# A change to a kernel

A Trainium2 kernel in raw Bass. Each change is traced through the code before it is run; then its result is given, and at the end why.

## The inputs

From the reference program:

~~~python
kernel_name = 'mk_audio_tower_d1_tok_audfeat1024_r4_bd32a4'
~~~

The reference program's inputs, by name, type and shape:

~~~text
x: float32 [16, 375, 256]
L0_tok_W: float32 [512, 256]
L0_tok_b: float32 [256]
L0_ffn_sim_matrix: float32 [256, 8]
L0_ffn_gates: float32 [8]
L0_ffn_q_proj: float32 [8, 256, 128]
L0_ffn_k_proj: float32 [8, 256, 128]
L0_ffn_v_proj: float32 [8, 256, 128]
L0_ffn_o_proj: float32 [8, 128, 256]
~~~

## The kernel

This version passes the check below. Parts that the changes do not touch are left out, as marked.

~~~python
import math
from contextlib import ExitStack
import concourse.bass as bass
from concourse import mybir
P = 128
ALU = mybir.AluOpType
ACT = mybir.ActivationFunctionType
F32 = mybir.dt.float32
F16 = mybir.dt.float16
AX_X = mybir.AxisListType.X
X_SCALE = 2.0 ** 6
LN_SCALE = 2.0 ** 11
# ... lines 13 to 20 left out
def audio_tower_kernel(nc, x, tok_w, tok_b, sim_matrix, gates, q_proj, k_proj, v_proj, o_proj, out):
    B, T1, C = x.shape
    T = T1 - 1
    E, _, D = q_proj.shape
    NT = -(-T // P)
    TP = NT * P
    LAST = T - (NT - 1) * P
    NC = C // P
# ... lines 29 to 33 left out
    PT_BLOCKS = NT + (NT - 1) * (NT - 1)
    PW = S_OFF[-1] + TP
    SCORE_SCALE = 1.0 / (Q_SCALE * Q_SCALE * math.sqrt(D))
    LOG_P = math.log(P_SCALE)
    with ExitStack() as ctx:
        def sb(name, shape, dt=F32):
            return ctx.enter_context(nc.sbuf_tensor(name, shape, dt))
        def sem(name):
            return ctx.enter_context(nc.semaphore(name))
        h = sb("h", [P, B, NT, C])
        w_qkv = sb("w_qkv", [P, 2, 3, NC, E, D], F16)
        w_o = sb("w_o", [P, 2, E * C], F16)
        w_tok = sb("w_tok", [P, 2, NC, C], F16)
        w_sim = sb("w_sim", [P, NC, 2, E], F16)
        ident = sb("ident", [P, P])
        ident16 = sb("ident16", [P, P], F16)
# ... lines 50 to 54 left out
        log_p = sb("log_p", [P, 1])
        region_a = sb("region_a", [P, 2 * NT * TP + PW])
        region_b = sb("region_b", [P, 4 * NT * C])
        region_c = sb("region_c", [P, 2 * E * C])
        def part(region, start, *dims):
            flat = region[:, start:start + math.prod(dims)]
            names = "abcd"[:len(dims)]
            sizes = {k: n for k, n in zip(names[1:], dims[1:])}
            return flat.rearrange(f"p ({' '.join(names)}) -> p {' '.join(names)}", **sizes)
        xinT = sb("xinT", [P, 2, 2, NC, TP], F16)
# ... lines 65 to 69 left out
        xs = [part(region_b, n * NT * C, NC, NT, P) for n in (0, 1)]
        xhl = [sb(f"xhl{n}", [P, 2, NC, NT, P], F16) for n in (1, 2)]
        xh_sum = sb("xh_sum", [P, NT, C + 2], F16)
        sum_column = sb("sum_column", [P, NT])
# ... lines 74 to 81 stand in the diff
        weighted = [region_b[:, 2 * E * P:3 * E * P].rearrange("p (e t) -> p e t", e=E),
                    region_c[:, 3 * E * P:4 * E * P].rearrange("p (e t) -> p e t", e=E)]
        logit_parts = sb("logit_parts", [P, NT, 2 * E])
        lg = sb("lg", [P, 10, NT, E])
        cmp = sb("cmp", [P, 4, NT, E * E])
        row3 = sb("row3", [P, 6, NT])
        mask16 = sb("mask16", [P, NT, P], F16)
        maskT = sb("maskT", [E, TP], F16)
        mask_all = sb("mask_all", [P, E, TP], F16)
        route_w = sb("route_w", [P, B, NT, E])
        xm = sb("xm", [P, E, 2 * NC, TP], F16)
        weighted_hl = [[xm[:, :, 2 * k + p, 0:P] for p in range(2)] for k in range(NT - 1)]
        qT = sb("qT", [P, 2, TP], F16)
        kT = sb("kT", [P, 2, TP], F16)
        vT = sb("vT", [P, 2, TP], F16)
        v_tok = sb("v_tok", [P, 2, NT, D], F16)
        scores = region_a[:, 2 * NT * TP:2 * NT * TP + PW]
# ... lines 99 to 102 left out
        exp2_hl = sb("exp2_hl", [P, 2, PT_BLOCKS * P], F16)
# ... lines 104 to 106 left out
        pT = sb("pT", [P, 2, PT_BLOCKS * P], F16)
        aoT = sb("aoT", [P, 2, TP], F16)
        aoT_last = sb("aoT_last", [P, 2, TP], F16)
        out_w = sb("out_w", [P, NT, E])
        out_w_last = sb("out_w_last", [P, NT, E])
        prod = part(region_c, 0, 2, E // 2, C)
        prod_sum = part(region_c, E * C, 3, C)
# ... lines 114 to 120 left out
        stage_o = part(region_c, 0, 2, E * C // 2)
        stage_tok = part(region_b, E * C, 2, NC, C)
# ... lines 123 to 126 left out
        RR = 32 + B
# ... lines 128 to 132 left out
        read_hl = exp2[:, C:C + C // 2].bitcast(F16)
        pick32 = exp2[:, 4 * P + NC * RR:4 * P + NC * RR + B]
        pick = sb("pick", [P, B, 1], F16)
# ... lines 136 to 138 left out
        d_mask = nc.dram_tensor("d_mask", [B, E * TP], F16, kind="Internal").ap()
        bank = [ctx.enter_context(nc.psum_tensor(f"bank{i}", [P, 512], F32)) for i in range(8)]
        qkv_bank = [bank[0], bank[1], bank[5]]
        out_bank = [bank[2], bank[3]]
        work = [bank[4], bank[7]]
        turn = [bank[6], bank[7]]
# ... lines 145 to 150 left out
        def as16(b, n):
            return b[:, 0:n // 2].bitcast(F16)
# ... lines 153 to 201 left out
        s_dots_done = sem("dots_done")
        s_cos_ready = sem("cos_ready")
        s_exp1_hi = sem("exp1_hi")
# ... lines 205 to 210 stand in the diff
        s_h2_ready = sem("h2_ready")
        s_stats2 = sem("stats2")
        s_moments2 = sem("moments2")
# ... lines 214 to 237 left out
        s_v_done = sem("v_done")
# ... lines 239 to 282 left out
        s_passed = sem("passed")
# ... lines 284 to 301 left out
        def early(m):
            return isinstance(m, int) and m == 0
        def final(b):
            return isinstance(b, int) and b == B - 1
# ... lines 306 to 317 left out
        SLOT = (0, 2, 1)
        LAST_TRIP = B - 3
        def by_trip(b):
            return not isinstance(b, int) or b <= LAST_TRIP
        def later(b):
# ... lines 323 to 328 stand in the diff
            if by_queue(f):
                engine.wait_ge(s_T2_moved, 32 * (f - 1))
            else:
# ... lines 332 to 335 left out
        def _(sp):
            def load_tiles(b):
                sp.dma_start(h[:, b, 0:NT - 1, :],
                             x[b, 1:1 + (NT - 1) * P, :].rearrange("(t p) c -> p t c", p=P)).then_inc(s_x_loaded[b], 16)
                first = 1 + (NT - 1) * P
# ... lines 341 to 344 left out
                sp.dma_start(h[0:SPLIT, b, NT - 1, :], x[b, first:first + SPLIT, :]).then_inc(s_x_loaded[b], 16)
            def load_token_weights(g, done):
                sp.dma_start(stage_tok[:, g, :, :],
                             tok_w[g * C:(g + 1) * C, :].rearrange("(c p) n -> p c n", c=NC)).then_inc(done, 16)
# ... lines 349 to 368 left out
            def first_rows_around(g):
# ... lines 370 to 372 left out
                sp.dma_start_transpose(xT[0][:, :, :, :].rearrange("p a c (t q) -> p (a c t) q", q=P),
# ... lines 374 to 425 left out
            load_weights(4)
            load_tiles(13)
            load_weights(5)
# ... lines 429 to 434 stand in the diff
                    sp.wait_ge(s_pv_done, n).then_inc(s_passed, 1)
                for p in range(2):
                    if p == 1:
# ... lines 438 to 440 left out
            def second_rows_around(f):
                for p, done in enumerate((s_hi2, s_lo2)):
                    sp.wait_ge(done, f + 1).then_inc(s_passed, 1)
# ... lines 444 to 446 left out
                    sp.dma_start_transpose(xT[1][:, p, :, :].rearrange("p c (t q) -> p (c t) q", q=P),
                                           xhl[1][:, p, :, :, :].rearrange("p c t q -> p (c t q)")).then_inc(s_T2_moved, 16)
            def store(n, t):
# ... lines 450 to 452 left out
                if t == NT - 1:
                    sp.dma_start(out[n, t * P + SPLIT:T, :], h[SPLIT:LAST, n, t, :]).then_inc(s_stored, 16)
            def last_stores(n):
# ... lines 456 to 458 left out
                for half in range(2):
                    cols = slice(half * C // 2, (half + 1) * C // 2)
                    sp.wait_ge(s_last_ready, 2 + half).then_inc(s_passed, 1)
                    sp.dma_start(out[n, 2 * P:2 * P + SPLIT, cols], h[0:SPLIT, n, 2, cols]).then_inc(s_stored, 16)
            def route_around():
# ... lines 464 to 466 left out
                sp.wait_ge(s_route_stored, 16).then_inc(s_passed, 1)
                sp.wait_ge(s_lo1, B).then_inc(s_passed, 1)
                sp.wait_ge(s_lo2, B).then_inc(s_passed, 1)
# ... lines 470 to 475 stand in the diff
                    load_output_weights()
                    mask_around(f)
                if f is not None and not early(m):
                    second_rows_around(f)
                if g is not None:
                    norms_out(g)
                    norms_in(g)
                if f is not None and not early(m):
                    mask_around(f)
                if m is not None and by_trip(m):
                    values_out(m)
                if g is not None:
                    first_rows_around(g)
                if m is not None and by_trip(m):
# ... lines 490 to 494 left out
                elif n is not None:
# ... lines 496 to 500 left out
        def _(pool):
# ... lines 502 to 507 left out
            g.tensor_copy(ident16[:, :], ident[:, :]).then_inc(s_consts, 1)
# ... lines 509 to 511 left out
            for n, first in enumerate((0, 32)):
                g.affine_select(out=pick32[:, :], in_=pick32[:, :], compare_op=ALU.not_equal,
                                fill=X_SCALE * W_SCALE / R_SCALE, base=-first, pattern=[[-1, B]],
# ... lines 515 to 517 left out
            g.memset(p_half[:, :], 0.5)
            g.memset(m_half[:, :], -0.5)
            g.memset(log_p[:, :], LOG_P)
            g.memset(causal[:, :], 0.0)
# ... lines 522 to 528 stand in the diff
            g.affine_select(out=causal[:, TP - P:TP], in_=causal[:, TP - P:TP], compare_op=ALU.is_ge, fill=MASKED,
                            base=0, pattern=[[-1, P]], channel_multiplier=1)
            g.affine_select(out=sum_column[:, NT - 1:NT], in_=sum_column[:, NT - 1:NT], compare_op=ALU.is_ge,
                            fill=0.0, base=LAST - 1, pattern=[[0, 1]], channel_multiplier=-1).then_inc(s_setup_pool, 1)
# ... lines 533 to 560 left out
            def row_scales(b):
# ... lines 562 to 570 left out
                if later(b):
                    pool.wait_ge(s_cos_ready, NT * b).then_inc(s_passed, 1)
                    pool.wait_ge(s_exp1_hi, NT * b).then_inc(s_passed, 1)
# ... lines 574 to 586 left out
            def low_1(b):
                pool.wait_ge(s_hi1, 2 * b + 1).then_inc(s_passed, 1)
                if later(b):
                    pool.wait_ge(s_att_done, NT * b).then_inc(s_passed, 1)
                g.tensor_tensor(xhl[0][:, 1, :, :, :], xs[0][:, :, :, :], xhl[0][:, 0, :, :, :],
                                ALU.subtract).then_inc(s_lo1, 1)
            def route_weights(b):
                at = [0]
                per = 6
                def after(ins):
                    ins.then_inc(s_weigh_pool, 1)
                    at[0] += 1
                    pool.wait_ge(s_weigh_pool, per * b + at[0]).then_inc(s_passed, 1)
# ... lines 600 to 611 left out
                assert at[0] == per
# ... lines 613 to 641 left out
            def low_probs(n):
                if final(n):
                    pool.wait_ge(s_pT_lo_turned, n - 1 - LAST_TRIP).then_inc(s_passed, 1)
                elif later(n):
                    pool.wait_ge(s_pT_moved, 32 * n).then_inc(s_passed, 1)
                for i in range(NT):
                    pool.wait_ge(s_exp2_hi, NT * n + i + 1).then_inc(s_passed, 1)
                    full = exp2[:, S_OFF[i]:S_OFF[i] + KEYS[i]].rearrange("p (j q) -> p j q", q=P)
                    done = g.tensor_tensor(probs_tile(1, i), full, probs_tile(0, i), ALU.subtract)
                done.then_inc(s_exp2_lo, 1)
            def step(i, g1, f, m, n):
                if n is not None and not final(n):
                    low_probs(n)
                    if by_trip(n):
                        values_low(n)
                if f is not None and not early(m):
                    norm_rows(1, f, LN_SCALE ** 4, NORM_EPS * NORM_EPS)
                if g1 is not None:
                    norm_rows(0, g1, 1.0, 1e-38)
                    row_scales(g1)
                if f is not None:
                    route_weights(f)
                if early(m):
# ... lines 665 to 671 left out
                elif n is not None:
                    sum_products(n, 0)
                    if g1 is not None:
# ... lines 675 to 677 left out
                if n is not None and not final(n):
# ... lines 679 to 699 left out
        def _(act):
            a = nc.scalar
            first = 1 + (NT - 1) * P
            act.wait_ge(s_zeroed, 1)
            act.dma_start(h[0:SPLIT, 0, NT - 1, :], x[0, first:first + SPLIT, :]).then_inc(s_x_loaded[0], 16)
            act.dma_start(h[SPLIT:LAST, 0, NT - 1, :], x[0, first + SPLIT:T1, :]).then_inc(s_x_ends[0], 16)
# ... lines 706 to 709 left out
            def split_in(b):
                par = b % 2
                for c in range(NC):
                    act.wait_ge(s_in_turned, NC * b + c + 1)
                    if c == 0 and (not isinstance(b, int) or b >= 2):
# ... lines 715 to 730 left out
            def high_1(b):
                act.wait_ge(s_xs1, NT * (b + 1))
                if later(b):
                    act.wait_ge(s_att_done, NT * b)
# ... lines 735 to 737 left out
            def high_2(b):
# ... lines 739 to 741 left out
                elif later(b):
                    act.wait_ge(s_turned2_hi, b)
                a.activation(xhl[1][:, 0, :, :, :], xs[1][:, :, :, :], ACT.Copy).then_inc(s_hi2, 1)
            def head_high(dst, src, done, count, ready, waits, scale):
                act.wait_ge(done, count)
                for q, v in waits:
                    act.wait_ge(q, v)
                a.activation(dst[:, 0, 0:T], src[:, 0:T], ACT.Copy, scale=scale).then_inc(ready, 1)
            qkv_out = 1.0 / (LN_SCALE * W_SCALE) * Q_SCALE
            def turned_rows(f):
# ... lines 752 to 754 left out
                a.activation(xT[0][:, 0, :, :].rearrange("p c t -> p (c t)"), as16(turn[0], NC * TP),
                             ACT.Copy).then_inc(s_T1, 1)
                act.wait_ge(s_turned1, 2 * f + 2)
                a.activation(xT[0][:, 1, :, :].rearrange("p c t -> p (c t)"), as16(turn[1], NC * TP),
                             ACT.Copy).then_inc(s_T1, 1)
            def exp_cosines(f, tiles=range(NT)):
                for t in tiles:
                    act.wait_ge(s_cos_ready, NT * f + t + 1)
                    if t == 0 and later(f):
                        act.wait_ge(s_exp1_lo, NT * f)
# ... lines 765 to 773 stand in the diff
                act.wait_ge(s_res_bias1, f + 1)
                if later(f):
                    act.wait_ge(s_h2_ready, NT * f)
                for t in range(NT):
                    a.activation(hx[:, t, :], h[:, f, t, :], ACT.Identity, bias=small[0][:, 9, t:t + 1],
                                 scale=small[0][:, 8, t:t + 1]).then_inc(s_hx_ready, 1)
            def turned_rows_2(f):
# ... lines 781 to 783 left out
                a.activation(xT[1][:, 0, :, :].rearrange("p c t -> p (c t)"), as16(turn[0], NC * TP),
                             ACT.Copy).then_inc(s_T2_hi, 1)
            def turned_mask(f):
# ... lines 787 to 789 left out
                a.activation(maskT[:, :], as16(turn[1] if later(f) else turn[0], TP)[0:E, :], ACT.Copy).then_inc(s_mask_row, 1)
            def route_exp(f):
                act.wait_ge(s_weigh_pool, 6 * f + 4)
                a.activation(lg[:, 7, :, :], lg[:, 6, :, :], ACT.Exp).then_inc(s_route_exp, 1)
            def exp_scores(n, i):
                act.wait_ge(s_scores_out, NT * n + i + 1)
                a.activation(neg_max[:, i:i + 1], row_max[:, i:i + 1], ACT.Identity, bias=log_p[:, :],
                             scale=-SCORE_SCALE).then_inc(s_negmax_ready, 1)
                act.wait_ge(s_negmax_ready, NT * n + i + 1)
                if i == 0:
                    if final(n):
                        act.wait_ge(s_pT_lo_turned, n - 1 - LAST_TRIP)
                    elif later(n):
# ... lines 803 to 806 left out
                sl = slice(S_OFF[i], S_OFF[i] + KEYS[i])
                a.activation(exp2[:, sl], scores[:, sl], ACT.Exp, bias=neg_max[:, i:i + 1],
                             scale=SCORE_SCALE, accum_out=sum2[:, i:i + 1]).then_inc(s_exp2_full, 1)
                a.activation(probs_tile(0, i), scores[:, sl].rearrange("p (j q) -> p j q", q=P), ACT.Exp,
                             bias=neg_max[:, i:i + 1], scale=SCORE_SCALE).then_inc(s_exp2_hi, 1)
# ... lines 812 to 820 left out
            def values_out(m):
                act.wait_ge(s_v_done, m + 1)
                if later(m):
                    act.wait_ge(s_v_blocks, m)
                a.activation(v_out[:, 0:T], qkv_bank[2][:, 0:T], ACT.Copy, scale=qkv_out).then_inc(s_v_hi, 1)
            def turned_values(n):
# ... lines 827 to 829 left out
                a.activation(v_tok[:, :, :, :].rearrange("p a t d -> p (a t d)"),
                             as16(turn[0], 2 * NT * D), ACT.Copy).then_inc(s_v_tok_ready, 1)
# ... lines 832 to 836 left out
            def turned_probs(n):
                act.wait_ge(s_pT_hi_turned, n - LAST_TRIP)
                act.wait_ge(s_pv_done, n)
                a.activation(pT[:, 0, :], as16(turn[1], PT_BLOCKS * P), ACT.Copy).then_inc(s_pT_hi, 1)
            def step(i, g1, f, m, n):
                def scale_pairs(lo, hi, n=n):
                    for p in range(lo, hi) if n is not None else ():
# ... lines 844 to 849 left out
                        elif q == 0 and final(n):
                            act.wait_ge(s_tile_summed, 2 * NT * n - (3 if t == 0 else 1))
                        elif q == 0 and later(n):
# ... lines 853 to 855 left out
                def high_v():
                    head_high(vT, qkv_bank[2], s_v_done, LAST_TRIP + 1 + E * (m - LAST_TRIP), s_v_hi,
# ... lines 858 to 861 left out
                if early(m):
# ... lines 863 to 875 left out
                if f is not None:
                    rest_of_residual(f)
                    exp_cosines(f)
                if n is not None:
                    if not final(n):
                        for i in range(NT):
                            exp_scores(n, i)
                        if by_trip(n):
# ... lines 884 to 887 left out
                        if f is not None:
# ... lines 889 to 891 left out
                    else:
# ... lines 893 to 900 left out
                        act.dma_start(out[n, (NT - 1) * P + SPLIT:T, :],
                                      h[SPLIT:LAST, n, NT - 1, :]).then_inc(s_stored, 16)
                        return
                if m is not None:
                    head_high(qT, qkv_bank[0], s_q_done, m + 1, s_q_hi,
                              [(s_scores_done, NT * m)] if later(m) else [], qkv_out)
                if f is not None and n is not None:
                    scale_pairs(0, 4)
                    turned_mask(f)
                    if by_trip(m):
# ... lines 911 to 916 left out
                    if g1 is not None:
                        high_1(g1)
                    scale_pairs(7, PAIRS)
                    if by_trip(m):
# ... lines 921 to 925 left out
                if m is not None:
# ... lines 927 to 959 left out
            a.activation(unused[:, :], log_p[:, :], ACT.Exp)
# ... lines 961 to 964 left out
            a.activation(gate_tmp[:, 1, :], gate_tmp[:, 0, :], ACT.Exp, scale=-1.0).then_inc(s_router_act, 1)
# ... lines 966 to 983 left out
            a.activation(unused[:, :], log_p[:, :], ACT.Exp)
# ... lines 985 to 998 left out
        def _(dve):
# ... lines 1000 to 1002 left out
            for w in work:
                v.memset(w[:, T:TP], 0.0).then_inc(s_pad_zeroed, 1)
# ... lines 1005 to 1021 left out
            def read_columns():
                dve.wait_ge(s_zeroed, 4)
                dve.wait_ge(s_setup_pe, 1)
                for at in (0, 32):
                    v.tensor_copy(read_xT[:, :, at:at + B],
# ... lines 1027 to 1042 left out
            def output_weights_low(k):
                sl = slice(k * (E * C // 2), (k + 1) * (E * C // 2))
# ... lines 1045 to 1066 left out
            def norm_stats(n, b, sums=True, tiles=range(NT)):
# ... lines 1068 to 1071 left out
                for k, t in enumerate(tiles):
# ... lines 1073 to 1086 left out
            def head_low(dst, src, hi, count, ready, scale):
                dve.wait_ge(hi, count)
                v.scalar_tensor_tensor(dst[:, 1, 0:T], src[:, 0:T], scale, dst[:, 0, 0:T],
# ... lines 1090 to 1118 left out
            def last_sum(n, t, half, lo, hi):
                w, at = last_width(t), t - 1 + half
                dve.wait_ge(s_last_done, at + 1)
                v.scalar_tensor_tensor(h[0:w, n, t, lo:hi], sum_bank[at][0:w, 0:hi - lo], inv_sum2[0:w, t:t + 1],
                                       h[0:w, n, t, lo:hi], ALU.mult, ALU.add).then_inc(s_last_ready, 1)
            def route(b):
                at = [0]
                def after(ins):
                    ins.then_inc(s_route_dve, 1)
                    at[0] += 1
                    dve.wait_ge(s_route_dve, RP * b + at[0])
                L, M = lg[:, 2, :, :], lg[:, 3, :, :]
# ... lines 1131 to 1134 left out
                v.tensor_copy(logit_parts[:, :, :].rearrange("p t e -> p (t e)"),
                              turn[0][:, 0:NT * 2 * E]).then_inc(s_logits_out, 1)
# ... lines 1137 to 1144 left out
                v.tensor_scalar(M, L, 0.0, None, ALU.is_gt)
# ... lines 1146 to 1148 left out
                v.tensor_reduce(row3[:, 0, :], M, AX_X, ALU.max)
# ... lines 1150 to 1161 left out
                v.tensor_tensor(mask16[:, :, 0:E], lg[:, 0, :, :], M, ALU.add).then_inc(s_mask_ready, 1)
                v.tensor_tensor(lg[:, 8, :, :], lg[:, 0, :, :], M, ALU.add).then_inc(s_mask_ready, 1)
                assert at[0] == RP
            def mask_tokens(b, e):
                if e % (E // 2) == 0:
                    dve.wait_ge(s_mask_loaded[e // (E // 2)], 16 * (b + 1))
                if e == 0:
# ... lines 1169 to 1174 stand in the diff
                                mask_all[:, e, 0:T].unsqueeze(1).broadcast_to([P, 2 * NC, T]),
                                ALU.mult).then_inc(s_xm_ready, 1)
            def cosines(f, t):
                if t == 0:
# ... lines 1179 to 1181 left out
                if t == 0 and later(f):
                    dve.wait_ge(s_exp1_hi, NT * f)
                v.scalar_tensor_tensor(cosine[:, t, t * P:TP].rearrange("p (a b) -> p a b", a=NT - t),
                                       rnorm_row[:, :].rearrange("p (b a) -> p a b", a=NT)[:, t:NT, :],
                                       small[0][:, 7, t:t + 1],
                                       work[t % 2][:, t * P:TP].rearrange("p (a b) -> p a b", a=NT - t),
                                       ALU.min, ALU.mult).then_inc(s_cos_ready, 1)
            def exp_low(f, t):
# ... lines 1190 to 1203 stand in the diff
                    rows = P if t < NT - 1 else LAST
                    dve.wait_ge(s_att_done, NT * f + k + 1)
                    v.reciprocal(inv_sum1[0:rows, t:t + 1], banks[t][0:rows, C:C + 1]).then_inc(s_sum1_i, 1)
# ... lines 1207 to 1216 left out
            def low_2(f):
# ... lines 1218 to 1220 left out
                elif later(f):
# ... lines 1222 to 1224 left out
            def turned_low_2(f):
                dve.wait_ge(s_turned2_lo, f + 1)
                v.tensor_copy(xT[1][:, 1, :, :].rearrange("p c t -> p (c t)"),
                              as16(turn[1], NC * TP)).then_inc(s_T2_lo, 1)
# ... lines 1229 to 1249 left out
            def last_values(n):
                dve.wait_ge(s_v_turned, n - LAST_TRIP)
                dve.wait_ge(s_pv_done, n)
                v.tensor_copy(v_tok[:, :, :, :].rearrange("p a t d -> p (a t d)"),
                              as16(bank[4], 2 * NT * D)).then_inc(s_v_tok_ready, 1)
# ... lines 1255 to 1262 left out
            def turned_probs_low(n):
                dve.wait_ge(s_pT_lo_turned, n - LAST_TRIP)
                dve.wait_ge(s_pv_done, n)
                v.tensor_copy(pT[:, 1, :], as16(turn[0], PT_BLOCKS * P)).then_inc(s_pT_lo, 1)
            def step(i, g1, f, m, n):
                def pairs(a, b):
                    if n is not None:
                        for p in range(a, b):
                            add_pair(n, p)
                def F(fn, *a):
                    if f is not None:
                        fn(f, *a)
                if early(m):
# ... lines 1276 to 1281 left out
                    v.memset(v_out[:, T:TP], 0.0)
# ... lines 1283 to 1297 left out
                if n is not None and f is not None:
# ... lines 1299 to 1301 left out
                    cosines(f, 2)
                    exp_low(f, 0)
                    exp_low(f, 1)
# ... lines 1305 to 1311 stand in the diff
                    residual(f)
                    if g1 is not None:
                        norm_stats(0, g1)
# ... lines 1315 to 1325 left out
                    if by_trip(m):
# ... lines 1327 to 1331 left out
                    if g1 is not None:
# ... lines 1333 to 1335 left out
                    if g1 is not None:
# ... lines 1337 to 1343 left out
                    if by_trip(m):
# ... lines 1345 to 1420 left out
            exp_lower(0)
# ... lines 1422 to 1443 left out
            exp_lower(1)
# ... lines 1445 to 1455 left out
        def _(pe):
            t_ = nc.tensor
            def turn_in(b):
                pe.wait_ge(s_x_loaded[b], 32)
                pe.wait_ge(s_x_ends[ends_of(b)], 16)
                for c in range(NC):
                    if b > 1:
                        pe.wait_ge(s_in_lo, NC * (b - 1 if b > 2 else 0) + c + 1)
                    for t in range(NT):
                        last = t_.transpose(turned_in(b)[c][:, t * P:(t + 1) * P], h[:, b, t, c * P:(c + 1) * P], ident[:, :])
                    last.then_inc(s_in_turned, 1)
            def projected(t):
                return bank[t // 2][:, (t % 2) * C:(t % 2 + 1) * C]
            def project_tile(b, t):
                for c in range(NC):
                    for xp, wp in ((0, 0), (0, 1), (1, 0)):
                        t_.matmul(projected(t), xinT[:, b % 2, xp, c, t * P:(t + 1) * P], w_tok[:, wp, c, :],
                                  start=(c == 0 and xp == 0 and wp == 0), stop=False, skip_group_check=True)
            def add_row(b, t):
                last = t_.matmul(projected(t), pick[:, b, :].broadcast_to([P, P]), read_hl[:, :], start=False, stop=True,
                                 skip_group_check=True)
                if t == NT - 2:
                    last.then_inc(s_tok_first, 1)
                if t == NT - 1:
                    last.then_inc(s_tok_done, 1)
# ... lines 1481 to 1490 left out
            for k in range(WARM):
                t_.matmul(bank[6][:, 0:P], mask16[:, 0, :], mask16[:, 0, :], start=True, stop=True)
# ... lines 1493 to 1496 left out
            for c in range(NC):
                last = t_.transpose(bank[4][:, c * B:(c + 1) * B], read_x[:, c * P:(c + 1) * P], ident[0:B, 0:B])
            last.then_inc(s_setup_pe, 1)
            for k in range(FILL):
                t_.matmul(bank[6][:, 0:P], mask16[:, 0, :], mask16[:, 0, :], start=True, stop=True)
            pe.wait_ge(s_tok_read, 16)
            pe.wait_ge(s_setup_dve, 2)
            for c in range(NC):
                last = t_.matmul(bank[4][0:RR, 0:C], read_xT[:, c, :], stage_tok[:, 1, c, :],
                                 start=(c == 0), stop=(c == NC - 1))
            last.then_inc(s_setup_pe, 1)
# ... lines 1508 to 1519 left out
            def turn_rows(n, b, part, dst, done):
                for c in range(NC):
                    for t in range(NT):
                        last = t_.transpose(as16(dst, NC * TP)[:, c * TP + t * P:c * TP + (t + 1) * P],
                                            xhl[n][:, part, c, t, :], ident16[:, :])
                last.then_inc(done, 1)
            def turn_first_high(b):
                pe.wait_ge(s_hi1, b + 1)
                turn_rows(0, b, 0, turn[0], s_turned1)
            def turn_first_low(b):
                pe.wait_ge(s_lo1, b + 1)
                turn_rows(0, b, 1, turn[1], s_turned1)
# ... lines 1532 to 1534 left out
            def split_product(dst, left, right, starts, stops, done=None):
                k = 0
                for lp, rp in ((0, 0), (0, 1), (1, 0)):
                    last = t_.matmul(dst, left[lp], right[rp], start=(starts and k == 0), stop=(stops and k == 2),
                                     skip_group_check=True)
                    k += 1
                if done is not None:
                    last.then_inc(done, 1)
            def unit(m, which, e):
                done, slot = (s_q_done, s_k_done, s_v_done)[which], SLOT[which]
                if which == 0:
                    pe.wait_ge(s_xm_ready, E * m + e + 1)
                if e == 0:
                    if early(m):
# ... lines 1549 to 1556 left out
                dst = qkv_bank[which][:, 0:T]
                for c in range(NC):
                    split_product(dst, [w_qkv[:, p, slot, c, e, :] for p in range(2)],
                                  [xm[:, e, p * NC + c, 0:T] for p in range(2)],
                                  e == 0 and c == 0, e == E - 1 and c == NC - 1,
                                  done if (e == E - 1 or which == 1 or which == 2 and not by_trip(m)) and c == NC - 1 else None)
            def dots(f, t):
                if t == 0 and isinstance(f, int) and f < 2:
                    pe.wait_ge(s_T1, 2 * (f + 1))
                elif t == 0:
                    pe.wait_ge(s_T1_moved, 16 * (f - 1))
                if t == 0:
                    if later(f):
                        pe.wait_ge(s_h2_ready, NT * f)
                if t == 2:
                    pe.wait_ge(s_cos_ready, NT * f + 1)
                for c in range(NC):
                    split_product(work[t % 2][:, t * P:T], [xT[0][:, p, c, t * P:(t + 1) * P] for p in range(2)],
                                  [xT[0][:, p, c, t * P:T] for p in range(2)], c == 0, c == NC - 1,
                                  s_dots_done if c == NC - 1 else None)
            def turn_exp(f):
                pe.wait_ge(s_exp1_lo, NT * f + NT - 1)
                k = 0
# ... lines 1580 to 1597 stand in the diff
                              start=False, stop=False, skip_group_check=True)
                    last = t_.matmul(banks[t][:, 0:C + 1], low, xh_sum[:, j, 0:C + 1], start=False, stop=(j == NT - 1),
                                     skip_group_check=True)
                last.then_inc(s_att_done, 1)
            def logits(f):
                second_rows_turned(pe, f)
                for t in range(NT):
                    dst = turn[0][:, t * 2 * E:(t + 1) * 2 * E]
                    for c in range(NC):
                        t_.matmul(dst, xT[1][:, 0, c, t * P:(t + 1) * P], w_sim[:, c, :, :].rearrange("p a e -> p (a e)"),
                                  start=(c == 0), stop=False, skip_group_check=True)
                    for c in range(NC):
                        last = t_.matmul(dst[:, 0:E], xT[1][:, 1, c, t * P:(t + 1) * P], w_sim[:, c, 0, :],
                                         start=False, stop=(c == NC - 1), skip_group_check=True)
                last.then_inc(s_logits_done, 1)
            def turn_mask(f):
                pe.wait_ge(s_mask_ready, 2 * (f + 1))
                second_rows_turned(pe, f)
                for t in range(NT):
                    last = t_.transpose(as16(turn[1] if later(f) else turn[0], TP)[:, t * P:(t + 1) * P], mask16[:, t, :], ident16[:, :])
                last.then_inc(s_mask_turned, 1)
            def score(n, i):
# ... lines 1620 to 1626 left out
                split_product(out_bank[i % 2][:, 0:KEYS[i]], [qT[:, p, i * P:(i + 1) * P] for p in range(2)],
                              [kT[:, p, 0:KEYS[i]] for p in range(2)], True, True, s_scores_done)
            def last_scores(n):
                pe.wait_ge(s_q_lo, n + 1)
                pe.wait_ge(s_k_lo, n + 1)
                for i in range(NT):
                    split_product(last_bank[i][:, 0:KEYS[i]], [qT[:, p, i * P:(i + 1) * P] for p in range(2)],
                                  [kT[:, p, 0:KEYS[i]] for p in range(2)], True, True, s_scores_done)
            def turn_v(n):
                pe.wait_ge(s_v_hi, n + 1)
                pe.wait_ge(s_v_lo, n - LAST_TRIP)
                for p in range(2):
                    for t in range(NT):
                        last = t_.transpose(as16(bank[4] if final(n) else turn[0], 2 * NT * D)[:, (p * NT + t) * D:(p * NT + t + 1) * D],
                                                vT[:, p, t * P:(t + 1) * P], ident16[:, :])
                last.then_inc(s_v_turned, 1)
            def turn_probs_low(n):
# ... lines 1644 to 1649 left out
                turn_probs_half(1, turn[0], s_pT_lo_turned)
            def turn_probs_high(n):
                turn_probs_half(0, turn[1], s_pT_hi_turned)
            def turn_probs_half(p, dst, done):
                for at in range(0, PT_BLOCKS * P, P):
                    last = t_.transpose(as16(dst, PT_BLOCKS * P)[:, at:at + P], exp2_hl[:, p, at:at + P], ident16[:, :])
                last.then_inc(done, 1)
# ... lines 1657 to 1659 left out
            def probs_v(n):
                if by_trip(n):
                    pe.wait_ge(s_pT_moved, 32 * (n + 1))
                    pe.wait_ge(s_v_tok_ready, 2 * (n + 1))
                else:
                    pe.wait_ge(s_pT_hi, n - LAST_TRIP)
                    pe.wait_ge(s_pT_lo, n - LAST_TRIP)
                    pe.wait_ge(s_v_tok_ready, 2 * (LAST_TRIP + 1) + n - LAST_TRIP)
                for j in range(NT):
                    nq = T - j * P
                    split_product(probs_bank(n)[:, j * P:T], [v_tok[:, p, j, :] for p in range(2)],
                                  [pT[:, p, PT_OFF[j]:PT_OFF[j] + nq] for p in range(2)], j == 0, j == NT - 1,
                                  s_pv_done if j == NT - 1 else None)
            def pair(n, p):
# ... lines 1674 to 1679 left out
                ahead = 4 if final(n) else 2
                if final(n) and p in (2, 3):
                    pe.wait_ge(s_pair_added, PAIRS * n + p - 3)
                if p >= ahead:
                    pe.wait_ge(s_pair_added, PAIRS * n + p - ahead + 1)
                split_product(pair_bank(n, p)[:, :], [heads_out(n)[:, k, t * P:(t + 1) * P] for k in range(2)],
                              [w_o[:, k, 2 * q * C:(2 * q + 2) * C] for k in range(2)], True, True, s_pair_done)
            def weighted_sum(t, half, lo, hi):
                w, dst = last_width(t), sum_bank[t - 1 + half]
                high, low = weighted_hl[t - 1]
                pe.wait_ge(s_weighted_hi, t)
                for e in range(E):
                    for p in range(2):
                        t_.matmul(dst[0:w, 0:hi - lo], high[:, e, 0:w], w_o[:, p, e * C + lo:e * C + hi],
# ... lines 1694 to 1697 left out
                for e in range(E):
                    last = t_.matmul(dst[0:w, 0:hi - lo], low[:, e, 0:w], w_o[:, 0, e * C + lo:e * C + hi],
                                     start=False, stop=(e == E - 1), skip_group_check=True)
                last.then_inc(s_last_done, 1)
            def step(i, g1, f, m, n):
                def F(fn, *a):
                    if f is not None:
                        fn(f, *a)
                def M(*us):
                    if m is not None:
                        for u in us:
                            unit(m, SLOT[u // E] if by_trip(m) else u // E, u % E)
                def N(fn, *a):
                    if n is not None:
# ... lines 1712 to 1719 left out
                if early(m):
                    M(*range(2))
                    pe.wait_ge(s_lo2, f + 1)
                    turn_rows(1, f, 1, turn[1], s_turned2_lo)
                    M(*range(2, 7))
                    logits(f)
                    M(*range(7, 13))
                    turn_mask(f)
                    M(*range(13, 24))
                    return
                if f is not None and n is not None:
                    M(0)
                    dots(f, 0)
                    M(1)
                    dots(f, 1)
                    M(2)
                    dots(f, 2)
                    M(3)
# ... lines 1738 to 1765 stand in the diff
                score(n, 0)
                score(n, 1)
                M(2, 3)
# ... lines 1769 to 1772 left out
                M(4, 5, 6, 7)
                turn_probs(n)
                M(8, 9)
                probs_v(n)
                M(10, 11)
                pair(n, 0)
                pair(n, 1)
                M(12)
                pair(n, 2)
                M(13)
                pair(n, 3)
                M(14)
                pair(n, 4)
                M(15)
                pair(n, 5)
                M(16)
                pair(n, 6)
                M(17)
                pair(n, 7)
                last_scores(m)
                M(*range(18, 24))
# ... lines 1794 to 1797 left out
                probs_v(m)
# ... lines 1799 to 1803 left out
            for c in range(NC):
                last = t_.matmul(bank[5][:, 0:E], ones[:, :], stage_sim[:, 1, c, :], start=(c == 0), stop=(c == NC - 1))
            last.then_inc(s_setup_pe, 1)
# ... lines 1807 to 1821 left out
            turn_exp(0)
# ... lines 1823 to 1830 left out
            turn_rows(1, 0, 0, turn[0], s_turned2_hi)
            project(9)
            pe.wait_ge(s_lo2, 1)
            turn_rows(1, 0, 1, turn[1], s_turned2_lo)
# ... lines 1835 to 1848 left out
            turn_exp(1)
# ... lines 1850 to 1858 left out
            turn_rows(1, 1, 0, turn[0], s_turned2_hi)
# ... lines 1860 to 1879 left out
~~~

## The check

Each version is built for the chip and then run in the instruction-level simulator with its race detector on. The run must end, and the outputs must be finite and agree with the reference within bounds. A version can fail by a data race, a semaphore race, a deadlock, NaN or inf, wrong values, a read of memory that it has not written, or a refusal by the build. The simulator fills memory that was never written with NaN and refuses most reads of bytes that still belong to an earlier tile.

## Change 1, to the kernel above

~~~diff
--- before.py
+++ after.py
@@ -74,8 +74,9 @@
         xT = [sb(f"xT{n}", [P, 2, NC, TP], F16) for n in (1, 2)]
         rnorm_row = sb("rnorm_row", [P, TP])
         cosine = part(region_a, 0, NT, TP)
-        exp1 = part(region_a, NT * TP, NT, T)
-        exp1_hl = sb("exp1_hl", [P, 2, NT, TP], F16)
+        exp1 = part(region_a, NT * TP, NT, TP)
+        exp1_hl = sb("exp1_hl", [P, 2, NT * (NT + 1) // 2, P], F16)
+        exp1_lower = sb("exp1_lower", [P, 2, NT * (NT - 1) // 2, P], F16)
         inv_sum1 = sb("inv_sum1", [P, NT])
         hx = part(region_b, 3 * NT * C, NT, C)
         route_row = part(region_b, 0, NT - 1, E, P)
@@ -205,6 +206,7 @@
         s_exp1_lo = sem("exp1_lo")
         s_exp1_turned = sem("exp1_turned")
         s_exp1_square = sem("exp1_square")
+        s_exp1_moved = sem("exp1_moved")
         s_sum1_i = sem("sum1_i")
         s_att_done = sem("att_done")
         s_hx_ready = sem("hx_ready")
@@ -323,6 +325,16 @@
             return not isinstance(b, int) or b > 0
         def by_queue(b):
             return not isinstance(b, int) or b > 1
+        ROW_AT, ROW_STEP = (1, 0, 5), (1, 4, 1)
+        ABOVE = slice(2, 5)
+        def exp1_row(p, t):
+            return exp1_hl[:, p, ROW_AT[t]:ROW_AT[t] + ROW_STEP[t] * (NT - 1 - t) + 1:ROW_STEP[t], :]
+        def exp1_block(p, j, t):
+            if j <= t:
+                return exp1_hl[:, p, ROW_AT[j] + ROW_STEP[j] * (t - j), :]
+            return exp1_lower[:, p, {(1, 0): 0, (2, 0): 1, (2, 1): 2}[j, t], :]
+        def as_blocks(ap):
+            return ap.rearrange("p (b q) -> p b q", q=P)
         def probs_tile(p, i):
             return exp2_hl[:, p, :].rearrange("p (k q) -> p k q", q=P)[:, i:i + (NT - 1) * i + 1:NT - 1, :]
         def second_rows_turned(engine, f):
@@ -429,6 +441,12 @@
             load_tiles(14)
             load_tiles(15)
             mask_around(0)
+            def exponentials_around(f):
+                sp.wait_ge(s_att_done, NT * f).then_inc(s_passed, 1)
+                for p, done in enumerate((s_exp1_hi, s_exp1_lo)):
+                    sp.wait_ge(done, NT * f + NT - 1).then_inc(s_passed, 1)
+                    sp.dma_start_transpose(exp1_lower[:, p, :, :],
+                                           exp1_hl[:, p, ABOVE, :].rearrange("p b q -> p (b q)")).then_inc(s_exp1_moved, 16)
             def probs_around(n):
                 sp.wait_ge(s_exp2_hi, NT * (n + 1)).then_inc(s_passed, 1)
                 if later(n):
@@ -470,6 +488,8 @@
                 sp.dma_start(route_row.rearrange("p t e q -> p (t e q)"),
                              d_route.partition_broadcast(P)).then_inc(s_route_row, 16)
             def step(i, g, f, m, n):
+                if f is not None and not early(m):
+                    exponentials_around(f)
                 if n is not None and by_trip(n):
                     probs_around(n)
                 if early(m):
@@ -522,7 +542,6 @@
             for b in (qT, kT, vT, aoT, aoT_last):
                 g.memset(b[:, :, :], 0.0)
             g.memset(exp2_hl[:, :, :], 0.0)
-            g.memset(exp1_hl[:, :, :, :], 0.0)
             g.memset(sum_column[:, :], LN_SCALE)
             g.memset(lower[:, :, :], 1.0).then_inc(s_setup_pool, 1)
             pool.wait_ge(s_setup_pool, 3).then_inc(s_passed, 1)
@@ -765,9 +784,9 @@
                         act.wait_ge(s_att_done, NT * f)
                     if t == 0:
                         act.wait_ge(s_exp_scale1, f + 1)
-                    a.activation(exp1[:, t, t * P:T], cosine[:, t, t * P:T], ACT.Exp, bias=log_p[:, :],
+                    a.activation(exp1[:, t, t * P:TP], cosine[:, t, t * P:TP], ACT.Exp, bias=log_p[:, :],
                                  scale=small[0][:, 6, t:t + 1])
-                    a.activation(exp1_hl[:, 0, t, t * P:T], cosine[:, t, t * P:T], ACT.Exp, bias=log_p[:, :],
+                    a.activation(exp1_row(0, t), as_blocks(cosine[:, t, t * P:TP]), ACT.Exp, bias=log_p[:, :],
                                  scale=small[0][:, 6, t:t + 1]).then_inc(s_exp1_hi, 1)
             def rest_of_residual(f):
                 act.wait_ge(s_res_scale1, f + 1)
@@ -1169,6 +1188,8 @@
                     second_rows_turned(dve, b)
                 if later(b):
                     dve.wait_ge(s_k_done, E * (b - 1) + e + 1)
+                    if e == 0 and by_trip(b - 1):
+                        dve.wait_ge(s_v_done, b)
                     if not by_trip(b - 1):
                         dve.wait_ge(s_v_done, LAST_TRIP + 1 + E * (b - 2 - LAST_TRIP) + e + 1)
                 v.tensor_tensor(xm[:, e, :, 0:T], xT[1][:, :, :, 0:T].rearrange("p a c t -> p (a c) t"),
@@ -1190,14 +1211,12 @@
                 dve.wait_ge(s_exp1_hi, NT * f + t + 1)
                 if t == 0 and later(f):
                     dve.wait_ge(s_att_done, NT * f)
-                v.tensor_tensor(exp1_hl[:, 1, t, t * P:T], exp1[:, t, t * P:T], exp1_hl[:, 0, t, t * P:T],
+                v.tensor_tensor(exp1_row(1, t), as_blocks(exp1[:, t, t * P:TP]), exp1_row(0, t),
                                 ALU.subtract).then_inc(s_exp1_lo, 1)
             def exp_lower(f):
                 dve.wait_ge(s_exp1_turned, f + 1)
-                turned = as16(turn[1], NC * TP).rearrange("p (a w) -> p a w", a=2)
-                for j in range(1, NT):
-                    at = sum(range(1, j)) * P
-                    v.tensor_copy(exp1_hl[:, :, j, 0:j * P], turned[:, :, at:at + j * P]).then_inc(s_exp1_square, 1)
+                v.tensor_copy(exp1_lower[:, :, :, :].rearrange("p a b q -> p (a b q)"),
+                              as16(turn[1], NC * TP)).then_inc(s_exp1_square, 1)
             def residual(f, banks=att_bank, tiles=range(NT)):
                 dve.wait_ge(s_hx_ready, NT * (f + 1)).then_inc(s_passed, 1)
                 for k, t in enumerate(tiles):
@@ -1305,7 +1324,6 @@
                     mask_scores(n, 0, out_bank[0])
                     mask_scores(n, 1, out_bank[1])
                     exp_low(f, 2)
-                    exp_lower(f)
                     mask_scores(n, 2, out_bank[0])
                     mask_tokens(m, E - 2)
                     mask_tokens(m, E - 1)
@@ -1580,18 +1598,19 @@
                 for p in range(2):
                     for j in range(1, NT):
                         for i in range(j):
-                            last = t_.transpose(as16(turn[1], NC * TP)[:, k * P:(k + 1) * P],
-                                                exp1_hl[:, p, i, j * P:(j + 1) * P], ident16[:, :])
+                            last = t_.transpose(as16(turn[1], NC * TP)[:, k * P:(k + 1) * P], exp1_block(p, i, j), ident16[:, :])
                             k += 1
                 last.then_inc(s_exp1_turned, 1)
             def attend(f, t, banks=att_bank, first=0):
                 if t == first:
                     pe.wait_ge(s_exp1_lo, NT * (f + 1))
                     pe.wait_ge(s_cos_ready, NT * (f + 1))
-                if t != NT - 1:
-                    pe.wait_ge(s_exp1_square, (NT - 1) * (f + 1))
+                if t == first and isinstance(f, int) and f < 2:
+                    pe.wait_ge(s_exp1_square, f + 1)
+                elif t == first:
+                    pe.wait_ge(s_exp1_moved, 32 * (f - 1))
                 for j in range(NT):
-                    high, low = (exp1_hl[:, p, j, t * P:(t + 1) * P] for p in range(2))
+                    high, low = (exp1_block(p, j, t) for p in range(2))
                     t_.matmul(banks[t][:, 0:C + 1], high, xh_sum[:, j, 0:C + 1], start=(j == 0), stop=False,
                               skip_group_check=True)
                     t_.matmul(banks[t][:, 0:C].rearrange("p (c q) -> p c q", c=NC), high, xhl[0][:, 1, :, j, :],
@@ -1738,28 +1757,28 @@
                     score(n, 0)
                     score(n, 1)
                     M(4)
-                    turn_exp(f)
                     score(n, 2)
-                    M(5)
+                    M(5, 6)
                     for t in range(NT):
                         attend(f, t)
-                    M(6, 7)
+                    ahead = (16, 17) if by_trip(m) else (8, 9)
+                    rest = [u for u in range(E, 3 * E) if u not in ahead]
+                    M(7, *ahead)
+                    probs_v(n)
                     pe.wait_ge(s_h2_ready, NT * (f + 1))
-                    M(8, 9)
-                    probs_v(n)
-                    M(10, 11, 12)
+                    M(*rest[0:3])
                     pair(n, 0)
                     pair(n, 1)
-                    M(13)
+                    M(rest[3])
                     pair(n, 2)
                     logits(f)
-                    M(14)
+                    M(rest[4])
                     pair(n, 3)
-                    M(15, 16)
+                    M(*rest[5:7])
                     turn_mask(f)
                     pair(n, 4)
                     for k in range(7):
-                        M(17 + k)
+                        M(rest[7 + k])
                         pair(n, 5 + k)
                     return
                 M(0, 1)
~~~

### Trace

1. Hunks in order.
- Buffers: `exp1` takes rows of TP. `exp1_hl` becomes six 128-blocks per half. `exp1_lower` is new.
- Semaphore `s_exp1_moved` is new.
- Helpers `exp1_row`, `exp1_block`, `as_blocks`, `ABOVE` are new.
- SP gains `exponentials_around(f)`, first in `step`.
- Pool loses the memset of `exp1_hl`.
- ACT exponentials run to TP.
- DVE: `mask_tokens` gains a wait on `s_v_done`; `exp_low` and `exp_lower` use the new layout; `exp_lower(f)` leaves the step.
- PE: `turn_exp` and `attend` use `exp1_block`; the square wait becomes 1 per f or `s_exp1_moved`; the step order of `M`, `probs_v`, `h2_ready` changes.

2. Sizes. `NT` is 3 (`ROW_AT` of three), so TP = 384. `stage_tok` and the turned size `NC * TP` against 2·3·128 = 768 give NC = 2, C = 256. Old `exp1_hl`: 2·3·384·2 = 4608 B. New: 2·6·128·2 = 3072, plus `exp1_lower` 2·3·128·2 = 1536, sum 4608. No growth. `exp1` ends at 2·NT·TP, exactly where `scores` starts.

3. Are the block indices consistent? Row 0: slice 1:4 gives 1,2,3. Row 1: slice 0:5:4 gives 0,4. Row 2: 5:6 gives 5. All six are distinct. `ABOVE` 2:5 holds (0,1),(0,2),(1,2). `exp1_lower` entries 0,1,2 are (1,0),(2,0),(2,1), the transposes in that order. `turn_exp` loops j=1,i=0; j=2,i=0; j=2,i=1: the same order, with k = 3p+b, so the flat copy `"p a b q -> p (a b q)"` lands right. In `attend`, j ≤ t takes row j column t, and j > t takes the transpose of (t, j). The mapping is right.

4. Is the removed memset missed? Row writes cover 128-wide blocks entirely, for both halves, and `exp1_lower` is written wholly by DVE (f = 0,1) or DMA. No byte is read unwritten. The memset carried no increment, so the `s_setup_pool` counts stay.

5. DMA transpose. Source `[P, 384]` fp16, destination `[P, 3, 128]`, SBUF, HWDGE, 2-byte, 256-byte offsets: the form of the xT transposes on the same queue. The Trainium skill's DMA page requires transposes of different streams to be serialized; these are all on SP as printed.

6. Data order of the DMA, f = 2. SP waits `s_att_done` 6 (attends 0 and 1 done, so `exp1_lower` is free), then `s_exp1_hi` 8 and `s_exp1_lo` 8: rows 0 and 1 of f = 2, exactly what `ABOVE` reads. Row 2 (block 5) may still be written, elsewhere. PE waits `32 * (f - 1)` = 32, both DMAs complete; f = 15 waits 448 = 14·32. The next overwrite of `exp1_hl` by ACT or DVE waits `s_att_done` NT·f, which follows the attend that waited for the DMA. Closed.

7. f = 0 and 1: `exp_lower` now increments once, and `attend` waits f+1. Matches. The wait sits at `t == first`, so later tiles follow in PE order. The prologue's exact attend calls are left out.

8. Can SP's new head block? It needs `exp_low(f, 1)`, which DVE issues before `mask_scores`, and ACT's `exp_cosines(f)`, before `exp_scores`. Both need dots(f) and T1 moved in an earlier step. `probs_around(n)` follows and feeds `probs_v`, after the attends. No cycle. `M(5, 6)` before attend needs xm tile 6, that is `mask_tokens(m, E - 2)`, after `mask_scores(n, 2)`, whose score PE has already issued. Closed.

9. Reordered units. With by_trip, u = 16,17 are which 1 (k), e = 0,1; otherwise 8,9 are also k. `rest` has 14 entries; 3+1+1+2+7 = 14, so all units run once. k e = 0,1 now finish before v in a by_trip m, so `s_k_done` no longer implies v has read xm. The added `s_v_done, b` at e = 0 covers it: v increments once per by_trip m, so m = 0..b-1 gives b; at b = 14, count 14. b = 15 uses 14 + 0 + e + 1. Correct.

10. v now ends at rest[7] = 15, after pair 4, formerly before it. Pair 4 needs pairs 0..2 added. ACT's `scale_pairs(0, 4)` comes first, so ACT is safe; DVE's lines around `if by_trip(m)` are left out.

11. `probs_v(n)` now precedes the `s_h2_ready` wait. Does `probs_bank` share a bank with `att_bank`, read by `residual`? Both definitions are left out. Holding v (bank 5) behind the wait while letting k run ahead fits an `att_bank` containing bank 5, with `probs_bank` outside it; it is not proved. Also k e = 0 writes bank 1 before `probs_v`, as in non-trip steps before.

12. Exponentials on columns T..TP. `cosines` already writes to TP, so bytes are written. Their source is `work[t % 2]`, zeroed once by `v.memset(w[:, T:TP], 0.0)`. Is it still zero? `work[1]` is bank 7, which is `turn[1]`; `turn_first_low` fills words 0..383 of it with fp16 pairs, and `dots` rewrites only to T. So for t = 1 the tail holds fp16 low halves read as fp32, not zero.

13. What follows from that? These columns are padded queries, and after transposing, padded keys, whose `xh_sum` and `xhl` rows need to be zero; `sum_column` is zeroed there by the select. A finite exponential then adds nothing; an infinite one gives NaN in tile 1. Low halves below 2 read as fp32 below 2 (fp16 exponent bits 15 give field at most 127); halves below 1 give under 2^-7. The factor is min(`rnorm_row`, small[7]) times small[6], whose lines are left out. A padded `rnorm_row` could be large, leaving small[7] as the bound. So overflow is possible, not shown. Padded output rows are not read (`rows = LAST`).

14. The removed step `exp_lower(f)` takes the `s_exp1_turned` wait. Bank 7 reuse: `turn_mask` waits `s_mask_ready`, which DVE raises after `cosines`. Attend still waits `s_cos_ready`. Closed.

15. Weighing. Layout, counts, DMA ordering and xm reuse close on printed lines. The riskiest accesses are the exponentials of the bank 7 tail, harmless if finite, and `probs_v` ahead of `h2_ready`. The DMA read of `exp1_hl` is closed by `sp.wait_ge(done, NT * f + NT - 1)`. No certain fault appears, so a pass is the likelier forecast; if it fails, NaN from the tail or a bank race come first.

Verdict before the run: it passes the check (chance of passing: 69 in 100).

### Result

The version produced NaN or inf.

~~~text
NonfiniteError: exp1_hl has 4 nonfinite elements, 0.01220703125%
~~~

## Trying a fix

Steps 12 and 13 found it. The message's percentage gives 4 of 32768 elements, 128 partitions by two blocks of 128: `exp1_row` of tile 1, the tile whose padded columns come from the bank 7 tail. One repair is to refill that tail; `dots` can, from padded `xT[0]`.

~~~diff
--- before.py
+++ after.py
@@ -1590,6 +1590,7 @@
                     pe.wait_ge(s_cos_ready, NT * f + 1)
                 for c in range(NC):
-                    split_product(work[t % 2][:, t * P:T], [xT[0][:, p, c, t * P:(t + 1) * P] for p in range(2)],
-                                  [xT[0][:, p, c, t * P:T] for p in range(2)], c == 0, c == NC - 1,
+                    to = TP if t % 2 else T
+                    split_product(work[t % 2][:, t * P:to], [xT[0][:, p, c, t * P:(t + 1) * P] for p in range(2)],
+                                  [xT[0][:, p, c, t * P:to] for p in range(2)], c == 0, c == NC - 1,
                                   s_dots_done if c == NC - 1 else None)
             def turn_exp(f):
~~~

Tile 1's dot products now overwrite the stale tail with products of padded tokens, likely zero since block (2, 2) already needed zero padded values. The exponential there stays finite. The write stays in bank 7 and adds no count; earlier reads of that bank also cover columns before T, so their ordering serves. Bank 4 keeps its zeroed tail. The remaining risk is a hidden race from `probs_v` ahead of `s_h2_ready` or the moved units. Chance of passing: 77 in 100.

The patched version passed the check.

The run confirms that refilling the bank 7 tail in `dots` cures the fault in the simulator; the patched version was not run on a chip. The patch gives up no part of the change and adds no wait. That the padded products are zero rests on left-out lines, and the run does not show their values. "Bank 4 keeps its zeroed tail" holds only until `turn_v` of the final `n` writes words 0 to 383 there; no printed line calls `dots` after that.

## Why change 1 failed

The rule is one of arithmetic, taken from the code: an exponential widened over padding must find there values whose result fits the narrowest output, here fp16 with its limit of 65504. The message names `exp1_hl`, not the fp32 `exp1` written just before from the same source, so likely the value passed 65504 and stayed finite in fp32. The trip is not named.

The memset of `w[:, T:TP]` happens once, and `turn_rows(…, turn[1], …)` and `turn_exp` overwrite its zeros in bank 7. The old code exponentiated only `t * P:T` and left zeroed padding, so the tail reached `cosine` but was never exponentiated.

A chip would be harmed if the same values arise: transposed, the infinity becomes a padded key, and infinity times the zeroed `sum_column` entry is NaN in a real row's sum (not run).

The trace in hindsight. Step 13 went wrong. Step 12 had found the stale tail, yet step 13 concluded "So overflow is possible, not shown" and step 15 ranked it "harmless if finite". Its bounds cover only halves below 2. A half in [2, 4) has fp16 exponent field 16, so as the top half of a word it gives fp32 exponent fields 128 to 135, values from 2 to below 512. It also never asked about the fp16 destination, whose limit is reached at an exponent near 11.1, far before fp32 overflows.

Step 12 named only `turn_first_low` as writer. Before f = 2 the printed early step also runs `turn_rows(1, f, 1, turn[1], s_turned2_lo)`. With values scaled by `LN_SCALE` of 2^11, as the `LN_SCALE ** 4` in `norm_rows(1, …)` suggests, residuals of 2 and more are plausible for a few elements.

The order that puts `probs_v` ahead of the `s_h2_ready` wait stands unchanged in the patched version, which passed, so it was no fault in the simulator.

To carry over. When a change widens an exponential's read into padding columns, find the last writer of those words on each trip, above all where a PSUM bank is shared, and bound the stale bits against the range of the narrowest output dtype.
